# Separate TensorE schedule for the final block without a GRU, and a reordered pair of VectorE split steps in the block head

A Trainium2 kernel in raw Bass, reviewed for correctness before it was run.

## The reference

~~~python
import numpy as np
import jax
import jax.numpy as jnp
def _softmax(x, axis=-1):
    return jax.nn.softmax(x, axis=axis)
def _gelu(x):
    return jax.nn.gelu(x, approximate=True)
def _silu(x):
    return jax.nn.silu(x)
def _sigmoid(x):
    return jax.nn.sigmoid(x)
def _layernorm(x, axis=-1, eps=1e-05):
    m = jnp.mean(x, axis=axis, keepdims=True)
    v = jnp.var(x, axis=axis, keepdims=True)
    return (x - m) / jnp.sqrt(v + eps)
def _scatter_add(tgt, idx, src, axis=0):
    return tgt.at[idx].add(src)
def _segment_sum(src, seg, n):
    return jax.ops.segment_sum(src, seg, n)
kernel_name = 'mk_adaln_ffn_d2_seqx_r4_fa6ca3'
def setup_inputs(seed: int=0):
    np.random.seed(seed)
    _w = jnp.asarray
    def _rec_inputs():
        import jax
        import jax.numpy as jnp
        _rk = jax.random.key(seed)
        x = -1.394e-06 + 0.9999 * jax.random.normal(jax.random.fold_in(_rk, 1), (4, 512, 512), jnp.float32)
        _lenS = 512 - jax.random.randint(jax.random.fold_in(_rk, 7), (4,), 0, max(1, 512 // 4) + 1, jnp.int32)
        _lenS2 = 512 - jax.random.randint(jax.random.fold_in(_rk, 8), (4,), 0, max(1, 512 // 4) + 1, jnp.int32)
        cond_2048 = -0.00499425 + 1.0058 * jax.random.normal(jax.random.fold_in(_rk, 11), (4, 512), jnp.float32)
        return (x, cond_2048)
    x, cond_2048 = _rec_inputs()
    def _L0_cond_setup():
        import jax, jax.numpy as jnp
        import numpy as np
        B, T, D = (16, 128, 512)
        key = jax.random.key(seed)
        k0, k1, k2, k3 = jax.random.split(key, 4)
        scale = 1.0 / np.sqrt(D)
        return {'initial_state': jax.random.normal(k0, (B, D), jnp.float32), 'inputs': jax.random.normal(k1, (B, T, D), jnp.float32), 'W_ih': jax.random.normal(k2, (D, 3 * D), jnp.float32) * scale, 'W_hh': jax.random.normal(k3, (D, 3 * D), jnp.float32) * scale, 'b_ih': jnp.zeros((3 * D,), jnp.float32), 'b_hh': jnp.zeros((3 * D,), jnp.float32)}
    _L0_cond_all = _L0_cond_setup()
    _L0_cond_in = {k: v for k, v in _L0_cond_all.items() if k in ('W_ih', 'W_hh', 'b_ih', 'b_hh')}
    del _L0_cond_all
    def _L0_ffn_setup():
        import jax, jax.numpy as jnp
        import numpy as np
        NUM_EXPERTS = 8
        RANK = 16
        TOP_K = 2
        SCALING = 32.0 / RANK
        IN_F = 512
        OUT_F = 512
        key = jax.random.key(seed)
        k1, k2, k3, k4, k5 = jax.random.split(key, 5)
        B, T = (4, 512)
        x = jax.random.normal(k1, (B, T, IN_F), dtype=jnp.float32)
        bound_w = 1.0 / np.sqrt(IN_F)
        weight = jax.random.uniform(k2, (OUT_F, IN_F), jnp.float32, -bound_w, bound_w)
        lora_A = jax.random.uniform(k3, (NUM_EXPERTS, RANK, IN_F), jnp.float32, -bound_w, bound_w)
        lora_B = 0.02 * jax.random.normal(k4, (NUM_EXPERTS, OUT_F, RANK), dtype=jnp.float32)
        router_w = jax.random.uniform(k5, (NUM_EXPERTS, IN_F), jnp.float32, -bound_w, bound_w)
        return {'x': x, 'weight': weight, 'lora_A': lora_A, 'lora_B': lora_B, 'router_w': router_w}
    _L0_ffn_all = _L0_ffn_setup()
    _L0_ffn_in = {k: v for k, v in _L0_ffn_all.items() if k in ('weight', 'lora_A', 'lora_B', 'router_w')}
    del _L0_ffn_all
    def _L1_cond_setup():
        import jax, jax.numpy as jnp
        import numpy as np
        N, C, L_IN, L_OUT = (32, 64, 512, 512)
        key = jax.random.key(seed)
        k1, k2 = jax.random.split(key)
        inp = jax.random.normal(k1, (N, C, L_IN), dtype=jnp.float32)
        grid = jax.random.uniform(k2, (N, L_OUT), dtype=jnp.float32) * 2.0 - 1.0
        return {'input': inp, 'grid': grid, 'padding_mode': 1, 'align_corners': 1}
    _L1_cond_all = _L1_cond_setup()
    _L1_cond_in = {k: v for k, v in _L1_cond_all.items() if k in ()}
    del _L1_cond_all
    def _L1_ffn_setup():
        import jax, jax.numpy as jnp
        import numpy as np
        NUM_EXPERTS = 8
        TOP_K = 2
        key = jax.random.key(seed)
        ks = jax.random.split(key, 7)
        B, S, H, I, E = (4, 512, 512, 512, NUM_EXPERTS)
        sc = 0.02
        return {'hidden_states': jax.random.normal(ks[0], (B, S, H), dtype=jnp.float32), 'gate_w': jax.random.normal(ks[1], (E, H), dtype=jnp.float32) * sc, 'gate_b': jax.random.normal(ks[2], (E,), dtype=jnp.float32) * sc, 'w1': jax.random.normal(ks[3], (E, 2 * I, H), dtype=jnp.float32) * sc, 'b1': jax.random.normal(ks[4], (E, 2 * I), dtype=jnp.float32) * sc, 'w2': jax.random.normal(ks[5], (E, H, I), dtype=jnp.float32) * sc, 'b2': jax.random.normal(ks[6], (E, H), dtype=jnp.float32) * sc}
    _L1_ffn_all = _L1_ffn_setup()
    _L1_ffn_in = {k: v for k, v in _L1_ffn_all.items() if k in ('gate_w', 'gate_b', 'w1', 'b1', 'w2', 'b2')}
    del _L1_ffn_all
    return {'x': x, 'cond_2048': cond_2048, 'L0_cond_W_ih': _L0_cond_in['W_ih'], 'L0_cond_W_hh': _L0_cond_in['W_hh'], 'L0_cond_b_ih': _L0_cond_in['b_ih'], 'L0_cond_b_hh': _L0_cond_in['b_hh'], 'L0_ffn_weight': _L0_ffn_in['weight'], 'L0_ffn_lora_A': _L0_ffn_in['lora_A'], 'L0_ffn_lora_B': _L0_ffn_in['lora_B'], 'L0_ffn_router_w': _L0_ffn_in['router_w'], 'L1_ffn_gate_w': _L1_ffn_in['gate_w'], 'L1_ffn_gate_b': _L1_ffn_in['gate_b'], 'L1_ffn_w1': _L1_ffn_in['w1'], 'L1_ffn_b1': _L1_ffn_in['b1'], 'L1_ffn_w2': _L1_ffn_in['w2'], 'L1_ffn_b2': _L1_ffn_in['b2']}
def reference(x, cond_2048, L0_cond_W_ih, L0_cond_W_hh, L0_cond_b_ih, L0_cond_b_hh, L0_ffn_weight, L0_ffn_lora_A, L0_ffn_lora_B, L0_ffn_router_w, L1_ffn_gate_w, L1_ffn_gate_b, L1_ffn_w1, L1_ffn_b1, L1_ffn_w2, L1_ffn_b2):
    import jax
    import jax.numpy as jnp
    def _L0_cond_ref(initial_state, inputs, W_ih, W_hh, b_ih, b_hh):
        import jax, jax.numpy as jnp
        import numpy as np
        B, T, D = (16, 128, 512)
        def cell(h, x):
            gi = x @ W_ih + b_ih
            gh = h @ W_hh + b_hh
            i_r, i_z, i_n = jnp.split(gi, 3, axis=-1)
            h_r, h_z, h_n = jnp.split(gh, 3, axis=-1)
            r = jax.nn.sigmoid(i_r + h_r)
            z = jax.nn.sigmoid(i_z + h_z)
            n = jnp.tanh(i_n + r * h_n)
            h_new = (1.0 - z) * n + z * h
            return (h_new, h_new)
        xs = jnp.swapaxes(inputs, 0, 1)
        _, hs = jax.lax.scan(cell, initial_state, xs)
        return jnp.swapaxes(hs, 0, 1)
    def _L0_ffn_ref(x, weight, lora_A, lora_B, router_w):
        import jax, jax.numpy as jnp
        import numpy as np
        NUM_EXPERTS = 8
        RANK = 16
        TOP_K = 2
        SCALING = 32.0 / RANK
        IN_F = 512
        OUT_F = 512
        B, T, D = x.shape
        N = B * T
        base = jnp.einsum('btd,od->bto', x, weight)
        logits = jnp.einsum('btd,ed->bte', x, router_w)
        probs = jax.nn.softmax(logits, axis=-1)
        topk_vals, topk_idx = jax.lax.top_k(probs, TOP_K)
        topk_vals = topk_vals / topk_vals.sum(axis=-1, keepdims=True)
        w_dense = jnp.zeros((N, NUM_EXPERTS), dtype=x.dtype).at[jnp.arange(N)[:, None], topk_idx.reshape(N, TOP_K)].set(topk_vals.reshape(N, TOP_K))
        x_flat = x.reshape(N, D)
        Ax = jnp.einsum('nd,erd->ner', x_flat, lora_A)
        expert_out = jnp.einsum('ner,ne,eor->no', Ax, w_dense, lora_B) * SCALING
        return base + expert_out.reshape(B, T, OUT_F)
    def _L1_cond_ref(input, grid, padding_mode, align_corners):
        import jax, jax.numpy as jnp
        import numpy as np
        N, C, L_IN, L_OUT = (32, 64, 512, 512)
        L = input.shape[2]
        if align_corners:
            ix = (grid + 1.0) * 0.5 * (L - 1)
        else:
            ix = ((grid + 1.0) * L - 1.0) * 0.5
        x0 = jnp.floor(ix)
        w1 = ix - x0
        w0 = 1.0 - w1
        i0 = x0.astype(jnp.int32)
        i1 = i0 + 1
        i0c = jnp.clip(i0, 0, L - 1)
        i1c = jnp.clip(i1, 0, L - 1)
        v0 = jnp.take_along_axis(input, i0c[:, None, :], axis=2)
        v1 = jnp.take_along_axis(input, i1c[:, None, :], axis=2)
        if padding_mode:
            return w0[:, None, :] * v0 + w1[:, None, :] * v1
        else:
            m0 = ((i0 >= 0) & (i0 < L)).astype(input.dtype)
            m1 = ((i1 >= 0) & (i1 < L)).astype(input.dtype)
            return (w0 * m0)[:, None, :] * v0 + (w1 * m1)[:, None, :] * v1
    def _L1_ffn_ref(hidden_states, gate_w, gate_b, w1, b1, w2, b2):
        import jax, jax.numpy as jnp
        import numpy as np
        NUM_EXPERTS = 8
        TOP_K = 2
        B, S, H = hidden_states.shape
        x = hidden_states.reshape(-1, H)
        logits = x @ gate_w.T + gate_b
        top_vals, top_idx = jax.lax.top_k(logits, TOP_K)
        routing = jax.nn.softmax(top_vals.astype(jnp.float32), axis=-1).astype(x.dtype)
        out = jnp.zeros_like(x)
        E = w1.shape[0]
        for e in range(E):
            h = x @ w1[e].T + b1[e]
            x_glu = h[:, 0::2]
            x_lin = h[:, 1::2]
            y = x_glu * jax.nn.sigmoid(1.702 * x_glu) * (x_lin + 1.0)
            ye = y @ w2[e].T + b2[e]
            we = jnp.sum(routing * (top_idx == e), axis=-1)
            out = out + ye * we[:, None]
        return out.reshape(B, S, H)
    x = x + _L0_ffn_ref(_L0_cond_ref(cond_2048, x, L0_cond_W_ih, L0_cond_W_hh, L0_cond_b_ih, L0_cond_b_hh), L0_ffn_weight, L0_ffn_lora_A, L0_ffn_lora_B, L0_ffn_router_w)
    x = x + _L1_ffn_ref(_L1_cond_ref(x, cond_2048, 1, 1), L1_ffn_gate_w, L1_ffn_gate_b, L1_ffn_w1, L1_ffn_b1, L1_ffn_w2, L1_ffn_b2)
    return x
_drawn_inputs = setup_inputs
def setup_inputs(seed=0):
    import zlib
    import numpy as np
    out = dict(_drawn_inputs(seed))
    spreads = {'L0_cond_b_ih': (0.0, 0.1), 'L0_cond_b_hh': (0.0, 0.305)}
    factors = {'L1_ffn_gate_b': 3.988, 'L1_ffn_b1': 8.0, 'L1_ffn_b2': 4.114}
    for name, (base, spread) in spreads.items():
        noise = np.random.default_rng([zlib.crc32(name.encode()), seed]).standard_normal(out[name].shape)
        drawn = base * np.exp(spread * noise) if base else spread * noise
        out[name] = jnp.asarray(drawn.astype(out[name].dtype))
    for name, factor in factors.items():
        out[name] = (out[name] * factor).astype(out[name].dtype)
    return out
~~~

## The kernel before

This version passed the check below.

Parts that the change does not touch are left out, as marked.

~~~python
import numpy as np
import concourse.bass as bass
from concourse import mybir
from contextlib import ExitStack
F32 = mybir.dt.float32
F16 = mybir.dt.float16
I32 = mybir.dt.int32
U32 = mybir.dt.uint32
ACT = mybir.ActivationFunctionType
ALU = mybir.AluOpType
B, T, D = 4, 512, 512
P = 128
K = D // P
TB = 64
NB = T // TB
N = B * TB
G3 = 3 * K
E = 8
RANK = 16
HALF = (K * 2 * D + K * D) // 2
HEAD = 12
ITERS = 4
STEPS = (TB - HEAD) // ITERS
CHUNK = 768
CONV = 2 * 2 * HALF // CHUNK
GIB = G3 * N
SPAN = 8
LAP = 2 * SPAN
LAPS = TB // LAP
assert LAPS * 4 == 2 * E and LAPS == B and 2 * LAPS == NB
TT = N // P
LORA_SCALE = 32.0 / RANK
AS, WS = 16.0, 64.0
PS = AS * WS
YS = AS / (PS * PS)
LEAD = 8
FREE = LEAD - 1
ORDER = [("up", 0), ("up", 1), ("down", 0), ("up", 2), ("down", 1), ("up", 3), ("down", 2),
         ("up", 4), ("down", 3), ("up", 5), ("down", 4), ("up", 6), ("down", 5), ("up", 7),
         ("down", 6), ("down", 7)]
EARLY = 3
BASE_CUT = (0, 0, 20, 36, 48)
PARTS = ((0, 0), (1, 0), (0, 1))
UP = [(half, k, w, a) for half in range(2) for k in range(K) for w, a in PARTS]
DOWN = [(h, w, a) for h in range(K) for w, a in PARTS]
LOW = [(t, k, w, a) for t in range(TT) for k in range(K) for w, a in PARTS]
GI = [(k, w, a) for k in range(K) for w, a in PARTS]
BASE = [(o, k, w, a) for o in range(K) for k in range(K) for w, a in PARTS]
SIZE = {"up": len(UP), "down": len(DOWN), "gi": len(GI)}
# ... lines 50 to 54 left out
def adaln_ffn_kernel(nc, x, h0, grid, w_ih, w_hh, b_ih, b_hh, w_base, lora_a, lora_b, w_router,
                     w_gate, b_gate, w_moe, b1, b2, ident, sel_all, iota_e, iota_f, out):
    scratch = nc.dram_tensor("moe_split", (2 * E, P, 2, HALF), F16).ap()
    gates_in = nc.dram_tensor("gates_in", (NB, P, GIB), F32).ap()
    ctx = ExitStack()
    with ctx:
        def sb(name, shape, dt):
            return ctx.enter_context(nc.sbuf_tensor(name, shape, dt))
        def pb(name):
            return ctx.enter_context(nc.psum_tensor(name, [P, 512], F32))
        def sem(name):
            return ctx.enter_context(nc.semaphore(name))
# ... lines 67 to 156 left out
        S = {n: sem(n) for n in names}
# ... lines 158 to 165 left out
        TOP_CHAIN = 2 + 4 * TT
        GRU_CHAIN = 9
        GRID_CHAIN = 11 + 7 * K
        PAIR = pieces(ORDER, STEPS)
        UPS = ended(PAIR, "up")
        GIS = pieces([("gi", m) for m in range(G3)], SPAN)
        GI_ENDS = ended(GIS, "gi")
# ... lines 173 to 177 left out
        def _(sp):
# ... lines 179 to 194 left out
            def load_x(v):
                sp.wait_ge(S["x_split"], v)
                sp.dma_start(xr[:, :, :], x[at(v * (NB - 1) % NB)]).then_inc(S["x_in"], 16)
            def load_half(n, par):
                sp.dma_start(wm32[0][:, par * HALF:(par + 1) * HALF], w_moe[at(n)]).then_inc(stage_in[par], 16)
# ... lines 200 to 206 left out
            for dst, src in ((stage_l0[:, :], w_base), (st_la, lora_a), (st_lb, lora_b)):
                sp.dma_start(dst, src).then_inc(S["l0_in"], 16)
            def lap(it, more):
                for q in range(4):
                    v = it * 2 + (1 + q // 2)
# ... lines 212 to 229 left out
            for par in range(2):
                sp.wait_ge(stored[par], 16 * E + 16)
                sp.wait_ge(gi_stored[par], 16 * (NB - 2) + 16)
            experts = scratch.rearrange("(e h) p l n -> e p h (l n)", h=2)
            def ffn_block(f, gi_next, x_next):
                if gi_next:
                    sp.wait_ge(S["h_ready"], f * TB + (TB + 1))
                    sp.dma_start(gi[:, bass.ds(f % 2 * GIB, GIB)],
                                 gates_in[at(f + 2)]).then_inc(S["gi_in"], 16)
                with sp.Fori(0, ITERS) as it:
                    for e in range(2):
                        sp.wait_ge(S["down_mm"], f * 32 + it * 8 + K * (e + 1))
                        sp.dma_start(wm[:, e].rearrange("p h l n -> p h (l n)"),
                                     experts[bass.ds(it * 2 + e, 1)]).then_inc(w_in[e], 16)
                if x_next:
                    sp.wait_ge(S["x1_done"], f * 2 + 2)
                    sp.dma_start(xr[:, :, :], x[at(f + 1)]).then_inc(S["x_in"], 16)
                sp.wait_ge(S["final_done"], f * 2 + 2)
                sp.dma_start(out[at(f)], x1[:, :, :]).then_inc(S["out_stored"], 16)
            with sp.Fori(0, NB - 2) as f:
                ffn_block(f, True, True)
            ffn_block(NB - 2, False, True)
            ffn_block(NB - 1, False, False)
            sp.wait_ge(S["out_stored"], 16 * NB + 16)
        @block.tensor
        def _(pe):
            mm = nc.tensor.matmul
            def gru(t, early=None):
                pe.wait_ge(S["h_ready"], t + 1)
                for g in (0, 2, 1):
                    if g == 1 and early:
                        early()
                    for j in range(K):
                        col = (g * K + j) * P
                        for k in range(K):
                            for w in range(2):
                                last = mm(pg[g][:, j], whh[:, w, k, col:col + P], hs[:, k],
                                          start=(k == 0 and w == 0), stop=(k == K - 1 and w == 1))
                    last.then_inc(S["gates_mm"], 1)
            def gi_piece(v, par, m, j):
                k, w, a = GI[j]
                if j == 0 and not (isinstance(v, int) and v * G3 + m < len(gi_bank)):
                    pe.wait_ge(S["gi_done"], v * G3 + (m + 1 - len(gi_bank)))
                i = mm(gi_bank[m % len(gi_bank)][:, 0:N], wih[:, w, k, m * P:(m + 1) * P],
                       xs[par][:, a, k],
                       start=(j == 0), stop=(j == len(GI) - 1))
                if j == len(GI) - 1:
                    i.then_inc(S["gi_mm"], 1)
            def up_piece(f, it, i, j):
                half, k, w, a = UP[j]
                e, tile = i // K, i % K
                if j == 0:
                    if tile == 0:
                        pe.wait_ge(w_in[e], (f * ITERS + it + 1) * 16)
                    if i == 0:
                        pe.wait_ge(S["sample_lo"], f + 2)
                    pe.wait_ge(S["act_done"], f * 32 + it * 8 + (i + FREE))
                at = k * 2 * D + half * D + tile * P
                r = mm(bank_up[i % 2][:, half * N:(half + 1) * N],
                       wm[:, e, at // HALF, w, at % HALF:at % HALF + P], hxs[:, a, k],
                       start=(k == 0 and w == 0 and a == 0), stop=(k == K - 1 and a == 1))
                if j == len(UP) - 1:
                    r.then_inc(S["up_mm"], 1)
            def down_piece(f, it, i, j):
                hh, w, a = DOWN[j]
                e, tile = i // K, i % K
                if j == 0:
                    pe.wait_ge(S["y_lo"], f * 32 + it * 8 + (i + 1 + LEAD))
                at = K * 2 * D + tile * D + hh * P
                r = mm(bank_acc[hh // 2][:, (hh % 2) * N:(hh % 2 + 1) * N],
                       wm[:, e, at // HALF, w, at % HALF:at % HALF + P], ys[:, i % 2, a],
                       start=False, stop=False, skip_group_check=True)
                if j == len(DOWN) - 1:
                    r.then_inc(S["down_mm"], 1)
            def base(f, first, last_):
                for o, k, w, a in BASE[first:last_]:
                    mm(bank_up[o // 2][:, (o % 2) * N:(o % 2 + 1) * N], wbase[:, w, k, o * P:(o + 1) * P], hxs[:, a, k],
                       start=(o % 2 == 0 and k == 0 and w == 0 and a == 0), stop=False, skip_group_check=True)
            def sample(first, last_):
                for l in range(first, last_):
                    for b in range(B):
                        dst = bank_acc[l // 2][:, (l % 2) * N + b * TB:(l % 2) * N + (b + 1) * TB]
                        for k in range(K):
                            for w, a in PARTS:
                                i = mm(dst, gm[:, w, b, k, l * P:(l + 1) * P], x1s[:, a, k, b * TB:(b + 1) * TB],
                                       start=(k == 0 and w == 0 and a == 0), stop=(k == K - 1 and a == 1))
                i.then_inc(S["sample_mm"], 1)
            def logits(w):
                for tt in range(TT):
                    for k in range(K):
                        i = mm(p_log[:, tt], hx[:, k, tt * P:(tt + 1) * P], w[:, k], start=(k == 0), stop=(k == K - 1))
                i.then_inc(S["router_mm"], 1)
            def head(s, f):
                if s == 0:
                    pe.wait_ge(S["h_hi"], f + 1)
                    pe.wait_ge(S["hx_copied"], f + 1)
                    logits(wr)
                if s == 1:
                    pe.wait_ge(S["h_lo"], f + 1)
                    for tt, k, w, a in LOW:
                        i = mm(bank_acc[0][:, tt * P:(tt + 1) * P], hxs[:, a, k, tt * P:(tt + 1) * P], wla[:, w, k],
                               start=(k == 0 and w == 0 and a == 0), stop=(k == K - 1 and a == 1))
                    i.then_inc(S["ax_mm"], 1)
                if s in (1, 2, 3, 4):
                    base(f, BASE_CUT[s - 1], BASE_CUT[s])
                if s == 3:
                    pe.wait_ge(S["axw_done"], f + 1)
                    for tt in range(TT):
                        i = mm(bank_acc[1][:, tt * P:(tt + 1) * P], axw[:, tt].rearrange("p e r -> p (e r)"), idt[:, :],
                               start=True, stop=True)
                    i.then_inc(S["axt_mm"], 1)
                if s == 4:
                    pe.wait_ge(S["ax_lo"], f + 1)
                    for o in range(K):
                        for w, a in PARTS:
                            i = mm(bank_up[o // 2][:, (o % 2) * N:(o % 2 + 1) * N], wlb[:, w, o * P:(o + 1) * P], axs[:, a],
                                   start=False, stop=(a == 1), skip_group_check=True)
                    i.then_inc(S["l0_mm"], 1)
                if s == 6:
                    pe.wait_ge(S["x1_lo"], f + 1)
                    sample(0, 2)
                if s == 7:
                    sample(2, 4)
                if s == 8:
                    pe.wait_ge(S["sample_done"], f * 2 + 2)
                    logits(wg)
                if s == 10:
                    pe.wait_ge(S["dense_w"], f * 2 + 2)
                    for tt in range(TT):
                        i = mm(p_wt[:, tt * P:(tt + 1) * P], tw[:, 2, tt], idt[:, :], start=True, stop=True)
                    i.then_inc(S["wt_mm"], 1)
                if s == 11:
                    pe.wait_ge(S["wt_lo"], f + 1)
                    for hh in range(K):
                        for w, a in PARTS:
                            mm(bank_acc[hh // 2][:, (hh % 2) * N:(hh % 2 + 1) * N], b2s[:, w, hh * P:(hh + 1) * P], wt[:, a],
                               start=(hh % 2 == 0 and w == 0 and a == 0), stop=False, skip_group_check=True)
            def weights_over_partitions(f, it):
                pe.wait_ge(S["wb_done"], f * ITERS + it + 1)
                for e in range(2):
                    for a in range(2):
                        i = mm(p_wb[:, e], sela[:, bass.ds(it * 2 + e, 1)], wt[:, a], start=(a == 0), stop=(a == 1))
                i.then_inc(S["wb_mm"], 1)
            def lap(it, visits):
                for s in range(LAP):
                    c = s // SPAN
                    gru(it * LAP + s)
                    if c < visits:
                        if s % SPAN == 0:
                            pe.wait_ge(S["x_split"], it * 2 + (2 + c))
                        for _, m, j in GIS[s % SPAN]:
                            gi_piece(it * 2 + (1 + c), (1 + c) % 2, m, j)
            def blk(g, gru_on):
                f = g - 1
                for s in range(HEAD):
                    if gru_on:
                        gru(g * TB + s)
                    head(s, f)
                with pe.Fori(0, ITERS) as it:
                    def pieces_of(some):
                        for kind, i, j in some:
                            (up_piece if kind == "up" else down_piece)(f, it, i, j)
                    for s in range(STEPS):
                        if gru_on:
                            gru(g * TB + it * STEPS + (HEAD + s), lambda: pieces_of(PAIR[s][:EARLY]))
                        else:
                            pieces_of(PAIR[s][:EARLY])
                        if s == 0:
                            weights_over_partitions(f, it)
                        pieces_of(PAIR[s][EARLY:])
            pe.wait_ge(S["x_split"], 1)
            for m in range(G3):
                if m % K == 0:
                    pe.wait_ge(S["wih_split"], m // K + 1)
                for j in range(len(GI)):
                    gi_piece(0, 0, m, j)
            pe.wait_ge(S["whh_split"], 3)
            with pe.Fori(0, LAPS - 1) as it:
                lap(it, 2)
            lap(LAPS - 1, 1)
            pe.wait_ge(S["const_in"], 16 * 6)
            pe.wait_ge(S["l0_split"], 3)
            pe.wait_ge(S["grid_chain"], LAPS * GRID_CHAIN + 1)
            with pe.Fori(1, NB) as g:
                blk(g, True)
            blk(NB, False)
        @block.scalar
        def _(act):
            def run(dst, src, func, **kw):
                return nc.scalar.activation(dst, src, func, **kw)
            def gru_r(t):
                act.wait_ge(S["r_pre"], t + 1)
                run(rg[:, :, :], pre[:, 0], ACT.Sigmoid, scale=1 / PS).then_inc(S["r_done"], 1)
            def gru_nz(t):
                act.wait_ge(S["n_pre"], t + 1)
                run(ng[:, :, :], na[:, :, :], ACT.Tanh, scale=1 / PS).then_inc(S["n_done"], 1)
                act.wait_ge(S["z_pre"], t + 1)
                run(zg[:, :, :], pre[:, 1], ACT.Sigmoid, scale=1 / PS).then_inc(S["z_done"], 1)
            def gi_out(v, m, half):
                act.wait_ge(S["gi_mm"], v * G3 + (m + 1))
                if half and m % (G3 // 2) == 0:
                    act.wait_ge(gi_stored[m // (G3 // 2)], v * 16)
                run(gi[:, half * GIB + m * N:half * GIB + (m + 1) * N], gi_bank[m % len(gi_bank)][:, 0:N],
                    ACT.Identity, bias=bi[:, m:m + 1]).then_inc(S["gi_done"], 1)
            def x_hi(v, par):
                act.wait_ge(S["x_in"], v * 16 + 16)
                if not (isinstance(v, int) and v < 2):
                    act.wait_ge(S["gi_mm"], v * G3 - G3)
                run(xs[par][:, 0], xr[:, :, :], ACT.Copy, scale=AS).then_inc(S["x_hi"], 1)
            def head_start(f):
                act.wait_ge(S["h_kept"], f * TB + (TB + 1))
                act.wait_ge(S["sample_lo"], f + 1)
                run(hx[:, 0:K // 2, :], hf_cols[:, 0:K // 2], ACT.Copy)
                act.wait_ge(S["down_mm"], f * 32 + LEAD)
                run(hxs[:, 0], hf_cols, ACT.Copy).then_inc(S["h_hi"], 1)
            def head_mid(s, f):
                if s == 5:
                    act.wait_ge(S["x1_done"], f * 2 + 2)
                    run(x1s[:, 0], x1[:, :, :], ACT.Copy, scale=AS).then_inc(S["x1_hi"], 1)
                if s == 9:
                    run(hxs[:, 0], hx[:, :, :], ACT.Copy).then_inc(S["sample_hi"], 1)
            def head_end(s, f):
                if s in (1, 8):
                    which = int(s == 8)
                    act.wait_ge(S["top_diff"], f * 2 + which + 1)
                    run(tpr[:, :, :], tdf[:, :, :], ACT.Sigmoid, scale=1 / AS).then_inc(S["top_prob"], 1)
                if s == 3:
                    act.wait_ge(S["axt_mm"], f + 1)
                    run(axs[:, 0], bank_acc[1][:, 0:N], ACT.Copy, scale=LORA_SCALE / WS).then_inc(S["ax_hi"], 1)
                if s in (6, 7):
                    q = s - 6
                    act.wait_ge(S["sample_mm"], f * 2 + (q + 1))
                    run(hx[:, 2 * q:2 * q + 2, :].rearrange("p k n -> p (k n)"), bank_acc[q][:, :], ACT.Copy,
                        scale=1 / WS).then_inc(S["sample_done"], 1)
                if s == 10:
                    act.wait_ge(S["wt_mm"], f + 1)
                    run(wt[:, 0], p_wt, ACT.Copy, scale=AS).then_inc(S["wt_hi"], 1)
            def tile_mid(f, it, i):
                act.wait_ge(S["y_done"], f * 32 + it * 8 + (i + 1 + LEAD))
                act.wait_ge(S["down_mm"], f * 32 + it * 8 + (i + FREE))
                run(ys[:, i % 2, 0], lin[:, i % 2], ACT.Copy).then_inc(S["y_hi"], 1)
            def tile_end(f, it, i):
                act.wait_ge(S["up_mm"], f * 32 + it * 8 + (i + 1))
                act.wait_ge(S["y_done"], f * 32 + it * 8 + (i + FREE))
                run(glu[:, i % 2], bank_up[i % 2][:, 0:N], ACT.Sigmoid, scale=1.702 / PS,
                    bias=b1sig[:, bass.ds(it * 2 + i // K, 1), i % K]).then_inc(S["sig_done"], 1)
            def l0_hi(q):
                act.wait_ge(S["l0_in"], 48)
# ... lines 478 to 480 left out
            def lap(it, visits):
                for s in range(LAP):
# ... lines 483 to 488 left out
                    if c < visits:
                        for m in (GI_ENDS[at - 1] if at else []) + (GI_ENDS[at] if at == SPAN - 1 else []):
                            gi_out(it * 2 + (1 + c), m, 1)
                    if visits == 2 and at == 1:
                        x_hi(it * 2 + (2 + c), c % 2)
                    if visits == 1 and s in (9, 10, 11):
                        l0_hi(s - 9)
            def blk(g, gru_on):
                f = g - 1
                head_start(f)
                for s in range(HEAD):
                    if gru_on:
                        gru_r(g * TB + s)
                    head_mid(s, f)
                    if gru_on:
                        gru_nz(g * TB + s)
                    head_end(s, f)
                with act.Fori(0, ITERS) as it:
                    for s in range(STEPS):
                        t = g * TB + it * STEPS + (HEAD + s)
                        if gru_on:
                            gru_r(t)
                        if s:
                            for i in UPS[s - 1]:
                                tile_mid(f, it, i)
                        if gru_on:
                            gru_nz(t)
                        for i in UPS[s]:
                            tile_end(f, it, i)
                    assert not UPS[STEPS - 1]
            def moe_hi(it, c):
                per = HALF // CHUNK
# ... lines 521 to 544 left out
            act.wait_ge(S["const_in"], 16 * 6)
            run(sela[:, :, :], sela32[:, :, :], ACT.Copy).then_inc(S["sel_ready"], 1)
            with act.Fori(0, LAPS - 1) as it:
                lap(it, 2)
            lap(LAPS - 1, 1)
            act.wait_ge(S["grid_chain"], LAPS * GRID_CHAIN + 1)
            with act.Fori(1, NB) as g:
                blk(g, True)
            blk(NB, False)
        @block.vector
        def _(dve):
            V = nc.vector
            tt_, ts_, stt_ = V.tensor_tensor, V.tensor_scalar, V.scalar_tensor_tensor
            def gru(t, base):
                n = [0]
                def link(i, *also):
# ... lines 561 to 564 left out
                    dve.wait_ge(S["gru_chain"], t * GRU_CHAIN + n[0])
                window = gi[:, bass.ds(base, GIB)].rearrange("p (m b t) -> p m b t", b=B, t=TB)
                def gates(g):
                    return now[:, g * K:(g + 1) * K]
                link(V.tensor_copy(now[:, :, :], window[:, :, :, 0:1]))
                dve.wait_ge(S["gates_mm"], t * 3 + 1)
                link(tt_(part[:, 0], pg[0][:, :, 0], gates(0), ALU.add))
                tt_(pre[:, 0], pg[0][:, :, 1], part[:, 0], ALU.add).then_inc(S["r_pre"], 1)
                dve.wait_ge(S["h_kept"], t + 1)
                dve.wait_ge(S["gates_mm"], t * 3 + 2)
                link(tt_(part[:, 2], pg[2][:, :, 0], bn[:, :, :], ALU.add))
                link(tt_(pre[:, 2], pg[2][:, :, 1], part[:, 2], ALU.add), "r_done")
                link(tt_(rn[:, :, :], pre[:, 2], rg[:, :, :], ALU.mult))
                tt_(na[:, :, :], rn[:, :, :], gates(2), ALU.add).then_inc(S["n_pre"], 1)
                dve.wait_ge(S["gates_mm"], t * 3 + 3)
                link(tt_(part[:, 1], pg[1][:, :, 0], gates(1), ALU.add))
                tt_(pre[:, 1], pg[1][:, :, 1], part[:, 1], ALU.add).then_inc(S["z_pre"], 1)
                dve.wait_ge(S["n_done"], t + 1)
                link(stt_(dh[:, :, :], ng[:, :, :], -AS, h[:, :, :], ALU.mult, ALU.add), "z_done")
                link(tt_(zd[:, :, :], dh[:, :, :], zg[:, :, :], ALU.mult))
                stt_(hs[:, :, 0], ng[:, :, :], AS, zd[:, :, :], ALU.mult, ALU.add)
                link(stt_(h[:, :, :], ng[:, :, :], AS, zd[:, :, :], ALU.mult, ALU.add))
                tt_(hs[:, :, 1], h[:, :, :], hs[:, :, 0], ALU.subtract).then_inc(S["h_ready"], 1)
                assert n[0] == GRU_CHAIN, n
            def x_lo(v, par):
                dve.wait_ge(S["x_hi"], v + 1)
                stt_(xs[par][:, 1], xr[:, :, :], AS, xs[par][:, 0], ALU.mult, ALU.subtract).then_inc(S["x_split"], 1)
            def top_a(which, f):
                base = (f * 2 + which) * TOP_CHAIN
                dve.wait_ge(S["router_mm"], f * 2 + which + 1)
                if which:
                    tt_(lg[:, :, :], p_log, bg16[:, :].unsqueeze(1).to_broadcast([P, TT, E]), ALU.add
                        ).then_inc(S["top_chain"], 1)
                else:
                    V.tensor_copy(lg[:, :, :], p_log).then_inc(S["top_chain"], 1)
                dve.wait_ge(S["top_chain"], base + 1)
# ... lines 601 to 604 left out
                apart(dve)
                for tt in range(TT):
                    V.max_index(tix[:, tt], top[:, tt], lg[:, tt]).then_inc(S["top_chain"], 1)
                tt_(tdf[:, :, 0:1], top[:, :, 0:1], top[:, :, 1:2], ALU.subtract)
                tt_(tdf[:, :, 1:2], top[:, :, 1:2], top[:, :, 0:1], ALU.subtract).then_inc(S["top_diff"], 1)
                dve.wait_ge(S["top_chain"], base + (1 + 2 * TT))
                V.tensor_copy(tif[:, :, :], tix[:, :, 0:2]).then_inc(S["top_chain"], 1)
            def top_b(which, f):
                base = (f * 2 + which) * TOP_CHAIN
                dve.wait_ge(S["top_chain"], base + (2 + 2 * TT))
                dve.wait_ge(S["top_prob"], f * 2 + which + 1)
                for tt in range(TT):
                    for c in range(2):
                        ts_(tw[:, c, tt], iote[:, :], tif[:, tt, c:c + 1], tpr[:, tt, c:c + 1], ALU.is_equal, ALU.mult
                            ).then_inc(S["top_chain"], 1)
                dve.wait_ge(S["top_chain"], base + TOP_CHAIN)
                tt_(tw[:, 2], tw[:, 0], tw[:, 1], ALU.add).then_inc(S["dense_w"], 1)
                if not which:
                    dve.wait_ge(S["dense_w"], f * 2 + 1)
                    dve.wait_ge(S["ax_mm"], f + 1)
                    tt_(axw[:, :, :, :], p_ax, tw[:, 2].unsqueeze(3).to_broadcast([P, TT, E, RANK]),
                        ALU.mult).then_inc(S["axw_done"], 1)
            def head(s, f):
                if s == 0:
                    dve.wait_ge(S["h_hi"], f + 1)
                    tt_(hxs[:, 1], hf_cols, hxs[:, 0], ALU.subtract).then_inc(S["h_lo"], 1)
                if s in (1, 8):
                    top_a(int(s == 8), f)
                if s in (2, 9):
                    top_b(int(s == 9), f)
                if s == 3:
                    dve.wait_ge(S["ax_hi"], f + 1)
                    stt_(axs[:, 1], bank_acc[1][:, 0:N], LORA_SCALE / WS, axs[:, 0], ALU.mult, ALU.subtract).then_inc(S["ax_lo"], 1)
                if s == 4:
                    dve.wait_ge(S["l0_mm"], f + 1)
                    dve.wait_ge(S["x_in"], f * 16 + (NB + 1) * 16)
                    dve.wait_ge(S["out_stored"], f * 16 + 16)
                    for q in range(2):
                        sl = slice(2 * q, 2 * q + 2)
                        stt_(x1[:, sl, :].rearrange("p k n -> p (k n)"), bank_up[q][:, :], 1 / PS,
                             xr[:, sl, :].rearrange("p k n -> p (k n)"), ALU.mult, ALU.add).then_inc(S["x1_done"], 1)
                if s == 5:
                    dve.wait_ge(S["x1_hi"], f + 1)
                    stt_(x1s[:, 1], x1[:, :, :], AS, x1s[:, 0], ALU.mult, ALU.subtract).then_inc(S["x1_lo"], 1)
                if s == 10:
                    dve.wait_ge(S["wt_hi"], f + 1)
                    stt_(wt[:, 1], p_wt, AS, wt[:, 0], ALU.mult, ALU.subtract).then_inc(S["wt_lo"], 1)
                    dve.wait_ge(S["sample_hi"], f + 1)
                    tt_(hxs[:, 1], hx[:, :, :], hxs[:, 0], ALU.subtract).then_inc(S["sample_lo"], 1)
            def tile(f, it, i):
                e = it * 2 + i // K
                if i == 0:
                    dve.wait_ge(S["wb_done"], f * ITERS + it + 2)
                dve.wait_ge(S["up_mm"], f * 32 + it * 8 + (i + 1))
                dve.wait_ge(S["y_lo"], f * 32 + it * 8 + (i + FREE))
                dve.wait_ge(S["sig_done"], f * 32 + it * 8 + (i + 1))
                stt_(lin[:, i % 2], bank_up[i % 2][:, N:2 * N], b1s[:, bass.ds(e, 1), 1, i % K],
                     wb[:, i // K], ALU.add, ALU.mult)
                stt_(glu[:, i % 2], bank_up[i % 2][:, 0:N], b1s[:, bass.ds(e, 1), 0, i % K],
                     glu[:, i % 2], ALU.add, ALU.mult).then_inc(S["act_done"], 1)
            def moe_lo(it, c):
                per = HALF // CHUNK
                q = c // per
                at = (c % per) * CHUNK
                dve.wait_ge(S["moe_hi"], it * CONV + (c + 1))
                stt_(wm[:, 1, q % 2, 1, at:at + CHUNK], wm32[0][:, (q % 2) * HALF + at:(q % 2) * HALF + at + CHUNK],
                     WS, wm[:, 1, q % 2, 0, at:at + CHUNK], ALU.mult, ALU.subtract).then_inc(S["moe_lo"], 1)
            def l0_lo(q):
                dve.wait_ge(S["l0_hi"], q + 1)
                dst, src, hi = ((wbase[:, 1].rearrange("p k n -> p (k n)"), stage_l0[:, :],
                                 wbase[:, 0].rearrange("p k n -> p (k n)")),
                                (wla[:, 1].rearrange("p k n -> p (k n)"), st_la, wla[:, 0].rearrange("p k n -> p (k n)")),
                                (wlb[:, 1], st_lb, wlb[:, 0]))[q]
                stt_(dst, src, WS, hi, ALU.mult, ALU.subtract).then_inc(S["l0_split"], 1)
            def lap(it, visits):
                for s in range(LAP):
                    gru(it * LAP + s, it * LAP + s)
                    if visits == 2 and s % SPAN == 2:
                        x_lo(it * 2 + (2 + s // SPAN), s // SPAN % 2)
                    if visits == 1 and s in (10, 11, 12):
                        l0_lo(s - 10)
                    for c in range(CONV):
                        if c * LAP // CONV == s:
                            moe_lo(it, c)
            def blk(g, gru_on):
                f = g - 1
                if gru_on:
                    dve.wait_ge(S["gi_in"], g * 16)
                for s in range(HEAD):
                    if gru_on:
                        gru(g * TB + s, g % 2 * GIB + s)
                    head(s, f)
                with dve.Fori(0, ITERS) as it:
                    for s in range(STEPS):
                        if gru_on:
                            gru(g * TB + it * STEPS + (HEAD + s), g % 2 * GIB + it * STEPS + (HEAD + s))
                        if s == 0:
                            dve.wait_ge(S["wb_mm"], f * ITERS + it + 1)
                            ts_(wb[:, :, :], p_wb, YS / AS, None, ALU.mult).then_inc(S["wb_done"], 1)
                        for i in UPS[s]:
                            tile(f, it, i)
# ... lines 706 to 714 left out
            dve.wait_ge(S["bias_in"], 16 * 6)
            step(tt_(bi[:, 0:2 * K], bi[:, 0:2 * K], bh[:, 0:2 * K], ALU.add))
            step(ts_(bi[:, :], bi[:, :], PS, None, ALU.mult))
            for q in range(3):
                dve.wait_ge(S["wih_hi"], q + 1)
                stt_(part_of(wih[:, 1].rearrange("p k n -> p (k n)"), q), part_of(wm32[0], q), WS,
                     part_of(wih[:, 0].rearrange("p k n -> p (k n)"), q), ALU.mult, ALU.subtract
                     ).then_inc(S["wih_split"], 1)
                if q == 0:
# ... lines 724 to 730 left out
            step(V.tensor_copy(hs[:, :, 0], h[:, :, :]))
            tt_(hs[:, :, 1], h[:, :, :], hs[:, :, 0], ALU.subtract).then_inc(S["h_ready"], 1)
            for q in range(3):
                dve.wait_ge(S["whh_hi"], q + 1)
                stt_(part_of(whh[:, 1].rearrange("p k n -> p (k n)"), q), part_of(wm32[1], q), WS,
                     part_of(whh[:, 0].rearrange("p k n -> p (k n)"), q), ALU.mult, ALU.subtract
                     ).then_inc(S["whh_split"], 1)
            x_lo(1, 1)
            dve.wait_ge(S["b2_hi"], 1)
            stt_(b2s[:, 1], b2f, WS, b2s[:, 0], ALU.mult, ALU.subtract).then_inc(S["b2_split"], 1)
            dve.wait_ge(S["gi_done"], G3)
            with dve.Fori(0, LAPS - 1) as it:
                lap(it, 2)
            lap(LAPS - 1, 1)
            dve.wait_ge(S["gi_done"], NB * G3)
            dve.wait_ge(S["const_in"], 16 * 6)
            with dve.Fori(1, NB) as g:
                blk(g, True)
            blk(NB, False)
        @block.gpsimd
        def _(pool):
            Q = nc.gpsimd
            def keep(t, col):
                pool.wait_ge(S["h_ready"], t + 2)
                apart(pool)
                dst = hf[:, :, :, col:col + 1] if isinstance(col, int) else hf[:, :, :, bass.ds(col, 1)]
                Q.tensor_copy(dst, h[:, :, :]).then_inc(S["h_kept"], 1)
            def grid_op(j, it):
                b = it * GRID_CHAIN + 1
                if j == 0:
                    pool.wait_ge(S["grid_in"], it * 16 + 16)
                else:
                    pool.wait_ge(S["grid_chain"], b + j)
                apart(pool)
# ... lines 765 to 771 left out
                elif j == 3:
                    i = tt(g_w1, g_i0, g_t, ALU.subtract)
                elif j == 4:
                    i = ts(g_w1, g_w1, 0.0, None, ALU.is_gt)
                elif j == 5:
                    i = tt(g_i0, g_i0, g_w1, ALU.subtract)
                elif j == 6:
                    i = tt(g_w1, g_t, g_i0, ALU.subtract)
# ... lines 780 to 805 left out
            def tile_y(f, it, i):
                pool.wait_ge(S["act_done"], f * 32 + it * 8 + (i + 1 + LEAD))
                Q.tensor_tensor(lin[:, i % 2], glu[:, i % 2], lin[:, i % 2], ALU.mult).then_inc(S["y_done"], 1)
                pool.wait_ge(S["y_hi"], f * 32 + it * 8 + (i + 1))
                Q.tensor_tensor(ys[:, i % 2, 1], lin[:, i % 2], ys[:, i % 2, 0], ALU.subtract).then_inc(S["y_lo"], 1)
            def lap(it):
                for s in range(LAP):
                    keep(it * LAP + s, it * LAP + s)
                    for j in range(GRID_CHAIN):
                        if j * LAP // GRID_CHAIN == s:
                            grid_op(j, it)
            def blk(g, gru_on):
                f = g - 1
                pool.wait_ge(S["h_kept"], f * TB + (TB + 1))
                pool.wait_ge(S["sample_lo"], f + 1)
                apart(pool)
                Q.tensor_copy(hx[:, K // 2:, :], hf_cols[:, K // 2:]).then_inc(S["hx_copied"], 1)
                if gru_on:
                    pool.wait_ge(S["hx_copied"], f + 1)
# ... lines 825 to 851 left out
def kernel(**inputs):
# ... lines 853 to 889 left out
    args = [nc.dram_tensor(f"in_{k}", v.shape, _mybir.dt.from_np(v.dtype), kind="ExternalInput").ap()
            for k, v in arrays.items()]
    out = nc.dram_tensor("out", (NB, P, K, N), F32, kind="ExternalOutput").ap()
# ... lines 893 to 897 left out
~~~

## The change

The final block has no recurrence to hide behind, so TensorE gets its own `last_blk` instead of the GRU-paced piece schedule. The first two `up` tiles are issued inside the head, the first ahead of the wait for the second top-2 selection and both ahead of the wait for the routing-weight split. The next pair's routing-weight broadcast and first two `up` tiles are issued around the last two `down` tiles. VectorE produces the low half of the sampled activations before the low half of the routing weights, so that the early `up` tiles can start.

~~~diff
--- before.py
+++ after.py
@@ -367,9 +367,9 @@
             def weights_over_partitions(f, it):
                 pe.wait_ge(S["wb_done"], f * ITERS + it + 1)
                 for e in range(2):
                     for a in range(2):
-                        i = mm(p_wb[:, e], sela[:, bass.ds(it * 2 + e, 1)], wt[:, a], start=(a == 0), stop=(a == 1))
+                        i = mm(p_wb[:, e], sela[:, bass.ds(it * 2 + e, 1)] if not isinstance(it, int) else sela[:, it * 2 + e], wt[:, a], start=(a == 0), stop=(a == 1))
                 i.then_inc(S["wb_mm"], 1)
             def lap(it, visits):
                 for s in range(LAP):
                     c = s // SPAN
@@ -378,26 +378,48 @@
                         if s % SPAN == 0:
                             pe.wait_ge(S["x_split"], it * 2 + (2 + c))
                         for _, m, j in GIS[s % SPAN]:
                             gi_piece(it * 2 + (1 + c), (1 + c) % 2, m, j)
-            def blk(g, gru_on):
+            def blk(g):
                 f = g - 1
                 for s in range(HEAD):
-                    if gru_on:
-                        gru(g * TB + s)
+                    gru(g * TB + s)
                     head(s, f)
                 with pe.Fori(0, ITERS) as it:
                     def pieces_of(some):
                         for kind, i, j in some:
                             (up_piece if kind == "up" else down_piece)(f, it, i, j)
                     for s in range(STEPS):
-                        if gru_on:
-                            gru(g * TB + it * STEPS + (HEAD + s), lambda: pieces_of(PAIR[s][:EARLY]))
-                        else:
-                            pieces_of(PAIR[s][:EARLY])
+                        gru(g * TB + it * STEPS + (HEAD + s), lambda: pieces_of(PAIR[s][:EARLY]))
                         if s == 0:
                             weights_over_partitions(f, it)
                         pieces_of(PAIR[s][EARLY:])
+            def last_blk(f):
+                def up(it, i):
+                    for j in range(SIZE["up"]):
+                        up_piece(f, it, i, j)
+                def down(it, i):
+                    for j in range(SIZE["down"]):
+                        down_piece(f, it, i, j)
+                def pair(it, more):
+                    for i in range(2, 2 * K):
+                        down(it, i - 2)
+                        up(it, i)
+                    down(it, 2 * K - 2)
+                    if more:
+                        weights_over_partitions(f, it + 1)
+                        up(it + 1, 0)
+                    down(it, 2 * K - 1)
+                    if more:
+                        up(it + 1, 1)
+                for s in range(HEAD):
+                    head(s, f)
+                    if s >= HEAD - 3 and s < HEAD - 1:
+                        up(0, s - (HEAD - 3))
+                weights_over_partitions(f, 0)
+                with pe.Fori(0, ITERS - 1) as it:
+                    pair(it, True)
+                pair(ITERS - 1, False)
             pe.wait_ge(S["x_split"], 1)
             for m in range(G3):
                 if m % K == 0:
                     pe.wait_ge(S["wih_split"], m // K + 1)
@@ -410,10 +432,10 @@
             pe.wait_ge(S["const_in"], 16 * 6)
             pe.wait_ge(S["l0_split"], 3)
             pe.wait_ge(S["grid_chain"], LAPS * GRID_CHAIN + 1)
             with pe.Fori(1, NB) as g:
-                blk(g, True)
-            blk(NB, False)
+                blk(g)
+            last_blk(NB - 1)
         @block.scalar
         def _(act):
             def run(dst, src, func, **kw):
                 return nc.scalar.activation(dst, src, func, **kw)
@@ -646,12 +668,12 @@
                 if s == 5:
                     dve.wait_ge(S["x1_hi"], f + 1)
                     stt_(x1s[:, 1], x1[:, :, :], AS, x1s[:, 0], ALU.mult, ALU.subtract).then_inc(S["x1_lo"], 1)
                 if s == 10:
+                    dve.wait_ge(S["sample_hi"], f + 1)
+                    tt_(hxs[:, 1], hx[:, :, :], hxs[:, 0], ALU.subtract).then_inc(S["sample_lo"], 1)
                     dve.wait_ge(S["wt_hi"], f + 1)
                     stt_(wt[:, 1], p_wt, AS, wt[:, 0], ALU.mult, ALU.subtract).then_inc(S["wt_lo"], 1)
-                    dve.wait_ge(S["sample_hi"], f + 1)
-                    tt_(hxs[:, 1], hx[:, :, :], hxs[:, 0], ALU.subtract).then_inc(S["sample_lo"], 1)
             def tile(f, it, i):
                 e = it * 2 + i // K
                 if i == 0:
                     dve.wait_ge(S["wb_done"], f * ITERS + it + 2)
~~~

## The check

The check is the build for the chip, then a run in the instruction-level simulator with its race detector on. The run must end, and the outputs must be finite and agree with the reference within bounds. The ways it can end:

A. it passes
B. a data race: two accesses to the same memory (SBUF, PSUM or DRAM) that nothing orders, a PSUM bank conflict among them
C. a semaphore race: a wait that different increments can meet, or an increment or clear that is not ordered with a wait and can change what the wait sees
D. deadlock or hang: instructions wait on each other for ever, whether the build finds the cycle, the simulator stops, or the run times out
E. NaN or inf turns up in an output or on the way
F. wrong values: finite, but they differ from the reference by more than the check allows
G. a read of memory that was never written or still holds another tile's data, or an access out of bounds
H. the build refuses the kernel: no space, an operand or instruction that the hardware rules do not allow, or a check of the builder such as low-precision accumulation
I. the chip stops the program with an error

## The review, before the run

**Trip counts.** `pair` issues downs 0..7 and ups 2..7. Ups 0 and 1 of trip 0 come from head steps 9 and 10, and those of trips 1..3 come from `pair(it, True)`. `weights_over_partitions` runs once with 0 and then with `it + 1` = 1, 2, 3. `up_mm` and `down_mm` each rise by 32 and `wb_mm` by 4, in the old tile order. The waits in ACT, DVE, Pool and SP therefore keep their meaning.

**Deadlock in the head.** With f = 7, `up(0, 0)` waits on three semaphores.
- `w_in[0]` must reach 29*16. SP issues that load once the previous block's downs and `final_done` are in.
- `act_done` must reach 231. With LEAD 8 that is tile 222, in the previous block.
- `sample_lo` must reach 9. DVE raises it at step 10 after `sample_hi`, which ACT raises at step 9.

None of these needs step 10 of PE. Under the old DVE order, `wt_hi` came first. It needs `wt_mm`, which now lies behind `up(0, 0)`, so that order would have closed a cycle. The swap removes it. In GRU blocks, `sample_hi` comes from ACT step 9, so the swap adds no new wait there.

**Deadlock in the pair tail.** `up(it+1, 0)` sits before `down(it, 7)`.
- It needs tile 6 finished. That takes up 6, `sig_done` 6 and `y_lo` of tile 4, and the last of these needs only down 2.
- Its weights need `down_mm` at f*32+(it+1)*8+4, which is down 3 of this trip and already issued.
- `wb_done` at f*4+it+2 is raised at the start of DVE's trip `it`.
- Down 7 needs `y_lo` of tile 7: ACT's `tile_mid(7)` needs down 5, and its `tile_mid(6)` needs down 4. Both are issued.
- `up(it+1, 1)` needs tile 7, which does not depend on the next pair.

**`wm` reuse.** `wm[:, 0]` is reloaded after down 3 and `wm[:, 1]` after down 7, while ups 4..7 precede down 7 on PE. Each load is waited for at `tile == 0`. Safe.

**`bank_up`.** The last head reader is DVE's x1 step. PE waits for `x1_lo` at step 6, and that step waits on `x1_hi`, which waits on both `x1_done`. Inside the loop, `act_done` of tile n-2 frees the bank. Safe.

**`bank_acc`.** `sample_done` is waited for at step 8, the `b2` start comes at step 11 and downs follow. Accumulation order and start flags are unchanged.

**`p_wb`.** The early broadcast overwrites it only after `wb_done` of the current trip. DVE rewrites `wb` only after its own tile 7. Safe.

**`hxs[:, 1]`.** The earlier write follows `l0_mm` (all base reads done) and `sample_hi`. `hx` is complete, since `router_mm` follows PE's wait on `sample_done`. PE's `sample_lo` wait covers both halves. Next-block waiters on `sample_lo` touch `hx` and `hxs`, not `wt`.

**Expressions.** `it + 1` goes into multiplications and `bass.ds`, forms already used with `it * LAP + s`. The integer case uses a plain index, giving `[E, P]` instead of `[E, 1, P]`. Both are valid stationary operands.

**Least trusted place.** The bank behind `p_wt` is not shown. `up(0, 1)` now writes `bank_up[1]` while ACT and DVE may read `p_wt`. The Trainium skill's PSUM page says that two engines in one bank and quadrant collide even at different columns.

Three `pg` banks, two `bank_up` and two `bank_acc` leave one, and `p_wb` fills 512 columns. `p_log` cannot share `bank_up`, because the ungated `base` at steps 2 and 3 would have raced the top-2 read in the version that passed. It cannot share `bank_acc`, because `logits(wr)` is not ordered after the previous block's final read. So `p_log` must live in the `p_wb` bank, and `p_wt` likely lives there or in a `bank_acc` bank. In the `p_wb` bank `wt_lo` at step 11 precedes the first broadcast, and in `bank_acc` it precedes the `b2` start.

Chances: A 91%, B 4%, C 1%, D 2%, E 0.3%, F 0.7%, G 0.3%, H 0.5%, I 0.2%.

Forecast: A

## The result

The version failed with a data race.

~~~text
RaceCondition: Single-core race (core 0)
WRITE(wb) without proper synchronization with prior op READ(wb) which is DVE instruction #8038, but this WRITE is only synchronized with DVE instructions through #8037.
Prior Instruction I-13296 : DVE TensorScalarPtr out=[dt.float32@lin_set+256:[[512, 128], [1, 256]]] in=[dt.float32@bank_up1_set+256:[[512, 128], [1, 256]], dt.float32@b1s_set:R[DVE_tmp_13301][[64, 128], [8, 1]], dt.float32@wb_set+256:[[512, 128], [1, 256]]] op0=AluOpType.add reverse0=False op1=AluOpType.mult reverse1=False apply_transpose=False is_tensor_scalar_addr=False is_scalar_tensor_tensor=True is_tensor_tensor_scan=False negate_second_output=False 
Current Instruction I-13136 : DVE TensorScalarPtr wait:S[wb_mm]>=R[DVE_tmp_13133] out=[dt.float32@wb_set:[[512, 128], [1, 512]]] in=[dt.float32@bank_wb_set:[[512, 128], [1, 512]], 0.00000095367431640625] op0=AluOpType.mult reverse0=False op1=AluOpType.bypass reverse1=False apply_transpose=False is_tensor_scalar_addr=False is_scalar_tensor_tensor=False is_tensor_tensor_scan=False negate_second_output=False  update:S[wb_done]++1
~~~

## The repair

A later version passed the same check. Against the failing version:

~~~diff
--- before.py
+++ after.py
@@ -407,20 +407,20 @@
                     down(it, 2 * K - 2)
                     if more:
                         weights_over_partitions(f, it + 1)
                         up(it + 1, 0)
                     down(it, 2 * K - 1)
                     if more:
                         up(it + 1, 1)
                 for s in range(HEAD):
                     head(s, f)
-                    if s >= HEAD - 3 and s < HEAD - 1:
-                        up(0, s - (HEAD - 3))
+                    if s >= HEAD - 2:
+                        up(0, s - (HEAD - 2))
                 weights_over_partitions(f, 0)
                 with pe.Fori(0, ITERS - 1) as it:
                     pair(it, True)
                 pair(ITERS - 1, False)
             pe.wait_ge(S["x_split"], 1)
             for m in range(G3):
                 if m % K == 0:
                     pe.wait_ge(S["wih_split"], m // K + 1)
                 for j in range(len(GI)):
@@ -715,18 +715,19 @@
                 for s in range(HEAD):
                     if gru_on:
                         gru(g * TB + s, g % 2 * GIB + s)
                     head(s, f)
                 with dve.Fori(0, ITERS) as it:
                     for s in range(STEPS):
                         if gru_on:
                             gru(g * TB + it * STEPS + (HEAD + s), g % 2 * GIB + it * STEPS + (HEAD + s))
                         if s == 0:
+                            dve.wait_ge(S["act_done"], f * 32 + it * 8 + LEAD)
                             dve.wait_ge(S["wb_mm"], f * ITERS + it + 1)
                             ts_(wb[:, :, :], p_wb, YS / AS, None, ALU.mult).then_inc(S["wb_done"], 1)
                         for i in UPS[s]:
                             tile(f, it, i)
                 dve.wait_ge(S["down_mm"], f * 32 + (32 + LEAD))
                 for q in range(2):
                     v = x1[:, 2 * q:2 * q + 2, :].rearrange("p k n -> p (k n)")
                     stt_(v, bank_acc[q][:, :], 1 / PS, v, ALU.mult, ALU.add).then_inc(S["final_done"], 1)
             n = [0]
~~~

## Which parts matter

Each of these was run through the same check:

- only the part of the repair at lines 416 to 417 (from `if s >= HEAD - 3 and s < HEAD - 1:`) of the failing version: failed with a data race, as before
- only the part of the repair at lines 724 to 724 (from `dve.wait_ge(S["wb_mm"], f * ITERS + it + 1)`) of the failing version: passed the check

## Why

**The write and its wait.** At the head of every DVE trip the block runs `dve.wait_ge(S["wb_mm"], f * ITERS + it + 1)` and then `ts_(wb[:, :, :], p_wb, YS / AS, None, ALU.mult)`. The tool's immediate 0.00000095367431640625 is YS / AS = 1/2^20, so this is the current instruction. `wb_mm` is its only wait.

**The read.** The prior instruction is the `lin` step of `tile`. It reads `bank_up1` at offset 256, `wb` at offset 256 and writes `lin` at offset 256. The `wb` half means `i // K` = 1 and the bank means odd `i`, so it is tile 5 or 7. Tile 5 is ordered, because DVE's tile 7 waits for `y_lo` of tile 5. That leaves tile 7.

**What `wb_mm` used to prove.** In the earlier schedule PE issued every piece of a trip, ending with `("down", 7)`. It called `weights_over_partitions` in the next trip.
- `down` 7 waits for `y_lo` at f*32+it*8+16.
- Pool raises that only after `act_done` of tile 7.
- The `glu` step that raises `act_done` follows tile 7's read of `wb` on DVE.

So `wb_mm` proved that all reads of the old `wb` were over.

**What it proves now.** `pair` issues `down(it, 2 * K - 2)`, which is down 6, then `weights_over_partitions(f, it + 1)`, and only later `down(it, 2 * K - 1)`, which is down 7. Down 6 waits for `y_lo` at f*32+it*8+15. That stands for tile 6 only, and no other PE wait ahead of the broadcast reaches tile 7. The next `wb_mm` therefore carries DVE's history only up to tile 6.

The message says the same: the write is synchronized through #8037, and the unordered read is #8038. This fits tile 6's `glu` and tile 7's `lin`, if the numbers count these instructions in sequence. The write has the lower I-number although it runs later, which fits a loop body entered again. The tool does not print the trip. By the code, any of the three rewrites after an early broadcast in the last block is exposed.

**The repair.** The added line is `dve.wait_ge(S["act_done"], f * 32 + it * 8 + LEAD)`. Pool's wait for tile n is n+1+LEAD. The last tile before trip `it` is n = f*32+it*8-1, so the threshold is exactly that tile's completion. DVE now waits for tile 7's `glu`, which follows its `lin` read. With only this line the version passed. It is a real ordering through a semaphore. In the GRU blocks it repeats what `wb_mm` already proves.

**The other part.** Moving the first two `up` tiles from head steps 9 and 10 to steps 10 and 11 does not touch `wb`. Alone it failed with a data race as before, and the version without it passed, so it is no part of the cure. Why it was made is not settled. The swap of the `sample_lo` and `wt_lo` steps is also unrelated, since it stayed in the version that passed.

Moving the broadcast back behind `down(it, 2 * K - 1)` should also restore the order (not run).

## On a chip

Probably only the checker objects: read and write sit in one in-order VectorE queue with tile 7's `glu` step between them, so the old `wb` should be consumed before it is overwritten. The VectorE page of the Trainium skill reports stale results for a same-engine read-after-write without a semaphore, removed by one intervening op. It measures no write after a read, so nothing shown proves the chip safe.

## The review in hindsight

The step that went wrong is "DVE rewrites `wb` only after its own tile 7. Safe." It took DVE program order as an ordering.

The code shows places where this kernel does not rely on that, for reads after DVE's own writes. `tile` makes DVE wait for DVE's own `wb_done`, and `top_b` makes it wait for its own `dense_w` and `top_chain`. The rewrite of `wb` has one wait, `wb_mm`, so the question was what `wb_mm` proves once the broadcast moves ahead of down 7.

The review had the needed fact under the pair tail: "Down 7 needs `y_lo` of tile 7". It used that fact to rule out a deadlock. It did not ask which buffer lost its ordering when the broadcast stopped following down 7.

The least trusted place, `p_wt` beside `bank_up[1]`, did not matter to the check: with only the `act_done` wait added, the early `up` tiles stayed at steps 9 and 10 and the version passed. The counts and the deadlock analysis held.

## What to carry to other kernels

When a producer is moved earlier, list every consumer wait on its semaphore and work out what that count proved before and after the move. An engine may have been ordered against its own earlier reads only through the round trip that the move shortens. Under this race detector, program order on VectorE does not order a rewrite against an earlier read by the same engine. Here a wait on the count raised by the step that follows the last reader on the same engine restored the order for the check.
